# A change to a kernel

A Trainium2 kernel in Tile for eight cores. Each change is traced through the code before it is run; then its result is given, and at the end why.

## The inputs

From the reference program:

~~~python
kernel_name = 'mk_macaron_d1_jaxref_r8_a635c9'
~~~

The reference program's inputs, by name, type and shape, before any split over the cores:

~~~text
L0_attn_x: bfloat16 [4, 512, 128]
L0_attn_W_qkv: bfloat16 [128, 384]
L0_attn_b_qkv: bfloat16 [384]
L0_attn_W_proj: bfloat16 [128, 128]
L0_attn_b_proj: bfloat16 [128]
L0_ffn_Wqkv: bfloat16 [6, 128, 3072]
L0_ffn_q_scale: bfloat16 [6, 64]
L0_ffn_k_scale: bfloat16 [6, 64]
L0_ffn_Wo: bfloat16 [6, 1024, 128]
L0_ffn_ln_g: bfloat16 [6, 128]
L0_ffn_ln_b: bfloat16 [6, 128]
L0_ffn_W1: bfloat16 [6, 128, 682]
L0_ffn_b1: bfloat16 [6, 682]
L0_ffn_W2: bfloat16 [6, 341, 128]
L0_ffn_b2: bfloat16 [6, 128]
~~~

## The kernel

This version passes the check below. Parts that the changes do not touch are left out, as marked.

~~~python
import math
from contextlib import ExitStack
import ml_dtypes
import numpy as np
import concourse.bass as bass
from concourse import mybir
from concourse.libnrt import PhysicalAddress
from concourse.kernels.custom_comms.subchip_allgather import plan
F32 = mybir.dt.float32
BF16 = mybir.dt.bfloat16
ACT = mybir.ActivationFunctionType
ALU = mybir.AluOpType
DEPTH = 6
NEG = -1e30
T = 256
# ... lines 16 to 21 stand in the diff
    return np.ascontiguousarray(a).astype(ml_dtypes.bfloat16)
def _consts():
    p = np.arange(128)
    c = {}
    c["ident"] = np.eye(128)
    c["cmat"] = np.eye(128) - 1.0 / 128
# ... lines 28 to 65 left out
        par.append(np.concatenate([m, ko.reshape(128, 1024)], axis=1))
    return c, np.concatenate(par, axis=0)
def _rot():
# ... lines 69 to 72 left out
    bs = (half + 0.4 * 64) / (1.4 * 64)
    sc = bs[None, :].astype(np.float64) ** ((t - 256) / 16)[:, None]
    tabs = np.stack([np.cos(fr) * sc, np.sin(fr) * sc, np.cos(fr) / sc, np.sin(fr) / sc])
    tabs = tabs.transpose(2, 0, 1).reshape(32, 4, 2, 2, 128)
# ... lines 77 to 83 stand in the diff
        self.refs = {}
    def op(self, eng, dur, fn, reads=(), writes=(), alloc=(), tab=None, mode="f", after=(), low=0.0):
        k = len(self.ops)
        deps = {}
        for nm in reads:
# ... lines 89 to 91 left out
        for nm, lat in after:
            for q in self.last.get(nm, ()):
                deps[q] = max(deps.get(q, 0.0), lat)
        banks = set()
        for nm in list(reads) + list(writes):
            if nm in self.refs:
                banks.add(nm)
        for nm, tag in alloc:
            self.refs[nm] = dict(tag=tag, n=0, bank=None)
# ... lines 101 to 107 stand in the diff
            if nm not in writes:
                self.last[nm] = [k]
        return k
    def join(self, name, parts):
# ... lines 112 to 116 left out
    def run(self, banks, warm):
        ops = self.ops
# ... lines 119 to 123 left out
        prio = [0.0] * n
        for k in range(n - 1, -1, -1):
            prio[k] = ops[k]["dur"] + max((l + prio[q] for q, l in succ[k]), default=0.0) - ops[k]["low"]
        free_at = {t: [(0.0, b) for b in bl] for t, bl in banks.items()}
        eng_free = dict(PE=0.0, ACT=0.0, DVE=0.0, PL=0.0)
        mode, tab = "f", "L"
# ... lines 130 to 134 left out
        while rdy:
            best = None
            cand = []
            for k, t in rdy.items():
# ... lines 139 to 141 left out
                if o["alloc"]:
# ... lines 143 to 145 left out
                    for tag, c in need.items():
                        if len(free_at[tag]) < c:
                            ok = False
                            break
                        st = max(st, sorted(z[0] for z in free_at[tag])[c - 1])
                if not ok:
# ... lines 152 to 162 stand in the diff
            if e == "PE":
# ... lines 164 to 181 stand in the diff
                ft, b = lst.pop(0)
                free_at[tag] = lst
                self.refs[nm]["bank"] = b
            fin = st + o["dur"]
# ... lines 186 to 192 stand in the diff
                if left[nm] == 0:
                    r = self.refs[nm]
                    free_at[r["tag"]].append((rel[nm], r["bank"]))
            for q, l in succ[k]:
                o2 = ops[q]
                o2["t"] = max(o2.get("t", 0.0), fin + l)
# ... lines 199 to 205 left out
def kernel(tc, ins, outs):
    nc = tc.nc
    with ExitStack() as es:
        cp = es.enter_context(tc.sbuf_pool(name="const", bufs=1))
        wk = es.enter_context(tc.sbuf_pool(name="work", bufs=2))
        ps = es.enter_context(tc.psum_pool(name="psum", bufs=1))
        _build(tc, nc, ins, outs, cp, wk, ps)
def _build(tc, nc, ins, outs, cp, wk, ps):
# ... lines 214 to 220 stand in the diff
        PE.matmul(out, lhsT, rhs, start=start, stop=stop, skip_group_check=True)
    def pe(cols):
        return cols * 0.00051 + 0.003
    def act(cols, psum=True):
        return (cols + (61 if psum else 112)) / 1200.0
    def dve(cols, acc=1):
        return 0.066 + cols / 960.0 / acc
# ... lines 228 to 234 left out
    call = np.concatenate([cst[k] for k in order], axis=1)
# ... lines 236 to 238 left out
    csb = cp.tile([128, early], BF16, name="csb")
# ... lines 240 to 245 left out
    for st in range(2):
# ... lines 247 to 249 left out
    for st in range(2):
# ... lines 251 to 263 left out
        off, n = offs[k]
        return csb[:, off:off + n] if off < early else csb2[:, off - early:off - early + n]
    ident, cmat, jmat, jblk = C("ident"), C("cmat"), C("jmat"), C("jblk")
# ... lines 267 to 279 left out
    vt = []
# ... lines 281 to 284 left out
    wraw, wv, wo, w2, w1r = [], [], [], [], []
    def load(l):
        t = wk.tile([128, 2048], BF16, name="wraw", tag="wraw", bufs=2)
        nc.sync.dma_start(out=t[:], in_=ins["L0_ffn_Wqkv"][l][:, 0:2048])
        wraw.append(t)
        t = cp.tile([128, 1024], BF16, name=f"wv{l}")
        nc.sync.dma_start(out=t[:], in_=ins["L0_ffn_Wqkv"][l][:, 2048:3072])
        wv.append(t)
# ... lines 293 to 299 stand in the diff
        nc.sync.dma_start(out=t[:, 0:2, :], in_=ins["L0_ffn_W2"][l][0:256, :].rearrange("(c p) n -> p c n", p=128))
        nc.sync.dma_start(out=t[0:85, 2, :], in_=ins["L0_ffn_W2"][l][256:341, :])
        w2.append(t)
# ... lines 303 to 317 left out
    tabs, b1t, w1g, wqk = {}, {}, {}, {}
    MC = [(0, 128), (128, 128), (256, 85)]
# ... lines 320 to 324 left out
    vec = cp.tile([128, 3, 6], F32, name="vec")
# ... lines 326 to 331 left out
    sps = banks["o"][1][:, 0:24].rearrange("p (a l) -> p a l", a=4)
    for i in range(4):
        mm(sps[:, i, :], srep[0:6, i].rearrange("l r f -> l (r f)"), ident[0:6, 0:6])
    svec = cp.tile([128, 4, 6], F32, name="svec")
    V.tensor_copy(svec[:], sps)
    snv = cp.tile([128, 4, 6], F32, name="snv")
# ... lines 338 to 344 stand in the diff
        for s in range(2):
# ... lines 346 to 357 stand in the diff
        def f1():
            bp = S(nm)
            for i in range(6):
                off, n = MC[i % 3]
                off += 341 * (i // 3)
                mm(bp[0:n, i:i + 1], w1r[l][:, off:off + n], lnb[:, l:l + 1], True, False)
                mm(bp[0:n, i:i + 1], b1all[0:6, off:off + n], ident[0:6, l:l + 1], False, True)
        def f2():
            bp = S(nm)
# ... lines 367 to 377 stand in the diff
                for s in range(2):
# ... lines 379 to 388 stand in the diff
    def send_next(cc, sem, st, dsts, src):
        for arm in tc.SwitchCoreId([POOL], n=128):
            me = plan(2, 0)[arm.pa.phys]
            if neighbours(me, st)[0]:
                w = me.writes[1 - me.rank]
                pa = PhysicalAddress.from_phys(w.dst)
                dst = dsts[st if me.rank == 0 else 1]
                cc.remote_dma(dst, src, remote_sem=cc.sems[sem + (0 if me.rank == 0 and st == 0 else 1)], pid=pa.pnc, routing_id=pa.rid, dma_engine_mask=w.engines)
    def recv_all(cc, items):
        for arm in tc.SwitchCoreId([POOL], n=128):
            me = plan(2, 0)[arm.pa.phys]
            for sem, dsts in items:
# ... lines 401 to 403 left out
    def swap_pair(cc, sem, dst, src):
        for arm in tc.SwitchCoreId([POOL], n=128):
# ... lines 406 to 408 left out
            cc.remote_dma(dst, src, remote_sem=cc.sems[sem], pid=pa.pnc, routing_id=pa.rid, dma_engine_mask=w.engines)
            cc.wait_inc(cc.sems[sem], 8, acquire=[dst])
    NS = 14
    def semof(call, l, i):
# ... lines 413 to 415 left out
    def msg(cc, call, l, i, st, dsts, src, reads, key):
        S.op("PL", 0.35, lambda: send_next(cc, semof(call, l, i), st, dsts, src()), reads=reads, writes=[f"{key}.{st}"])
    def halo(key, st):
        return [(f"{key}.0", HALO)] if st == 1 else []
    xt = {}
    def newx():
        return wk.tile([128, B], F32, name="x", tag="x", bufs=8)
    def shifted(k, st, xname, h, hkey):
        box = {}
        def f0():
            box["xs"] = wk.tile([128, B], BF16, name="xs", tag="xs", bufs=4)
            V.tensor_copy(box["xs"][0:64, :], xt[xname][0:64, :])
        S.op("DVE", 0.135, f0, reads=[xname], writes=[k + "xs0"])
        S.op("ACT", act(127, False), lambda: A.copy(box["xs"][64:128, 1:B], xt[xname][64:128, 0:B - 1]), reads=[xname, k + "xs0"], writes=[k + "xs1"])
        S.op("DVE", 0.069, lambda: V.tensor_copy(box["xs"][64:128, 0:1], h[64:128, :]), reads=[k + "xs0"], writes=[k + "xs2"], after=halo(hkey, st))
        S.join(k + "xs", [k + "xs0", k + "xs1", k + "xs2"])
# ... lines 432 to 443 stand in the diff
        S.op("ACT", act(n), f2, reads=[k + "v"], writes=[k + "lv"], tab="L")
        def f3():
            box["rs"] = wk.tile([128, n], F32, name="lnrs", tag=f"lnrs{n}")
            A.activation(box["rs"][:], box["lv"][:], ACT.Exp, scale=-0.5)
        S.op("ACT", act(n, False), f3, reads=[k + "lv"], writes=[k + "rs"], tab="L")
        return box
    def attn_layer(cc, call, l, st, xin):
        k = f"a{call}.{l}.{st}."
        kh = f"h{call}.{l}."
# ... lines 453 to 462 stand in the diff
                    V.tensor_copy(d, sr)
            S.op("ACT" if hf else "DVE", act(512) if hf else dve(512), f, reads=[k + f"V{hf}"], writes=[k + f"v{hf}"])
# ... lines 465 to 478 stand in the diff
                    mm(S(kg + "J")[:, 0:256], jblk, W[g, "sq"][:, s].rearrange("p z t -> p (z t)"), s == 0, s == 1)
            S.op("PE", 2 * pe(256), f, reads=[kg + "sq"], writes=[kg + "J"], alloc=[(kg + "J", "o")])
            def f(g=g, kg=kg):
                W[g, "ln"] = wk.tile([128, 256], F32, name="lns", tag="lns", bufs=3)
                A.activation(W[g, "ln"][:], S(kg + "J")[:, 0:256], ACT.Ln, scale=float(2.0 ** 24), bias=tinyb[:])
            S.op("ACT", act(256), f, reads=[kg + "J"], writes=[kg + "ln"], tab="L")
            def f(g=g, kg=kg):
                W[g, "rn"] = wk.tile([128, 1, 2 * B], BF16, name="rn", tag="rn", bufs=3)
                A.activation(W[g, "rn"][:, 0, :], W[g, "ln"][:], ACT.Exp, scale=-0.5, bias=l2b[:])
# ... lines 488 to 494 stand in the diff
                def f(g=g, kind=kind):
                    W[g, kind] = wk.tile([128, 2, 2, B], BF16, name="ab"[kind] * 2, tag="ab"[kind] * 2, bufs=3)
                    V.tensor_tensor(W[g, kind][:], W[g, "xh"][:], tabs[call, l][:, kind, st], ALU.mult)
                S.op("DVE", dve(512, 2), f, reads=[kg + "xh", f"tab{call}.{l}"], writes=[kg + f"m{kind}"])
            def f(g=g):
                W[g, "qk"] = wk.tile([128, 2, 2, B], BF16, name=f"qk{st}{g}", bufs=1)
                for s in range(2):
                    V.tensor_tensor(W[g, "qk"][:, s], W[g, 0][:, s], W[g, 1][:, 1 - s], ALU.add)
            S.op("DVE", 2 * dve(256, 2), f, reads=[kg + "m0", kg + "m1"], writes=[kg + "qk"])
            def f(g=g):
                W[g, "khs"] = wk.tile([128, 2, 32], BF16, name=f"khs{g}", bufs=2)
                G.tensor_copy(W[g, "khs"][:], W[g, "qk"][:, :, 1, B - 32:B])
            S.op("PL", 0.18, f, reads=[kg + "qk"], writes=[kg + "khs"])
# ... lines 508 to 515 left out
            def f(g=g, kg=kg):
                qk = W[g, "qk"]
                for r in range(4):
                    mm(S(kg + f"S{r}")[:, 0:160], ident, msk[st], True, False)
                for s in range(2):
                    for hb in range(2):
                        for r in range(4):
                            pr = slice(32 * r, 32 * r + 32)
                            if hb == 0:
                                mm(S(kg + f"S{r}")[:, 0:128], qk[pr, s, 1, :], qk[pr, s, 0, :], False, s == 1)
# ... lines 526 to 532 stand in the diff
                        W[g, "pt"] = wk.tile([128, 4, 160], BF16, name="pt", tag="pt", bufs=3)
                    A.activation(W[g, "pt"][:, r, :], S(kg + f"S{r}")[:, 0:160], ACT.Exp, scale=8.0)
                S.op("ACT", act(160), f, reads=[kg + f"S{r}"] + ([kg + "pt0"] if r else []), writes=[kg + f"pt{r}"], tab="L")
            def f(g=g, kg=kg):
                ot = S(kg + "O")[:, 0:260].rearrange("p (r d) -> p r d", r=4)
                pt = W[g, "pt"]
                vh = rv[l, st][:].rearrange("p (h d) -> p h d", h=16)
                for r in range(4):
                    mm(ot[:, r, :], pt[:, r, 0:128], vt[st][:, 4 * g + r, :], r == 0, False)
                for r in range(4):
                    mm(ot[0:32, r, :], pt[:, r, 128:160], vh[:, 4 * g + r, :], False, True)
            S.op("PE", 8 * pe(65) + 0.11, f, reads=[kg + f"pt{r}" for r in range(4)] + [k + "v"], writes=[kg + "O"], alloc=[(kg + "O", "o")], mode="c",
                 after=halo(kh + "v", st))
            def f(g=g, kg=kg):
                W[g, "rd"] = wk.tile([128, 4, 1], F32, name="rd", tag="rd", bufs=4)
                V.reciprocal(W[g, "rd"][:], S(kg + "O")[:, 0:260].rearrange("p (r d) -> p r d", r=4)[:, :, 64:65])
            S.op("DVE", 0.09, f, reads=[kg + "O"], writes=[kg + "rd"])
            def f(g=g, kg=kg):
                ot = S(kg + "O")[:, 0:260].rearrange("p (r d) -> p r d", r=4)
                W[g, "om"] = wk.tile([128, 4, 64], BF16, name="om", tag="om", bufs=4)
                V.tensor_tensor(W[g, "om"][:], ot[:, :, 0:64], W[g, "rd"][:].to_broadcast([128, 4, 64]), ALU.mult)
            S.op("DVE", dve(256), f, reads=[kg + "O", kg + "rd"], writes=[kg + "om"])
            def f(g=g, kg=kg):
# ... lines 556 to 562 stand in the diff
            S.op("DVE", dve(256, 2), f, reads=[kg + "T"], writes=[kg + "oT"])
# ... lines 564 to 570 stand in the diff
            V.tensor_tensor(xt[xm][:], S(k + "y")[:, 0:B], xt[xin][:], ALU.add)
        S.op("DVE", dve(B), f, reads=[k + "y", xin], writes=[xm])
        msg(cc, call, l, 5, st, [rm[l, 0][64:128, :], rm[l, 1][64:128, :]], lambda: xt[xm][64:128, B - 1:B], [xm], kh + "m")
        return xm
    def ffn_layer(cc, call, l, st, xin):
        k = f"f{call}.{l}.{st}."
        bx = shifted(k, st, xin, rm[l, st], f"h{call}.{l}.m")
        bl = ln(k, [k + "xs"], lambda: bx["xs"][:])
# ... lines 579 to 592 stand in the diff
            for i in range(3):
                n = MC[i][1]
                A.activation(W["gl"][0:n, i, :], S(k + "G")[0:n, B * i:B * i + B], ACT.Gelu, bias=b1t[l][0:n, 3 + i:4 + i])
        S.op("ACT", 3 * act(B), f, reads=[k + "G", f"b1t{l}"], writes=[k + "gl"], tab="G")
        def f():
            for i in range(3):
                n = MC[i][1]
                V.scalar_tensor_tensor(W["u"][0:n, i, :], S(k + "A")[0:n, B * i:B * i + B], b1t[l][0:n, i:i + 1], W["gl"][0:n, i, :], ALU.add, ALU.mult)
        S.op("DVE", 3 * dve(B), f, reads=[k + "A", k + "gl"], writes=[k + "u"])
        def f():
# ... lines 603 to 609 stand in the diff
            V.scalar_tensor_tensor(xt[xo][:], S(k + "z")[:, 0:B], vec[:, 2, l:l + 1], xt[xin][:], ALU.add, ALU.add)
        S.op("DVE", dve(B), f, reads=[k + "z", xin], writes=[xo])
        return xo
    X = [cp.tile([128, B], F32, name=f"X{st}") for st in range(2)]
    def macaron_ffn(cc, call, Xn):
        items = []
        for l in range(DEPTH):
            for i, bufs in [(6, rx), (4, rv), (5, rm)]:
                sl = slice(0, 32) if i == 4 else slice(64, 128)
                items.append((semof(call, l, i), [bufs[l, 0][sl, :], bufs[l, 1][sl, :]]))
            for g in range(4):
                items.append((semof(call, l, g), [rk[l, 0, g][:, 0:64], rk[l, 1, g][:, 0:64]]))
        S.op("PL", 2.0, lambda: recv_all(cc, items), reads=Xn, writes=[f"recv{call}"])
        cur = []
        for st in range(2):
            k = f"n{call}.{st}."
            box = {}
            def f(st=st, box=box):
                box["xb"] = wk.tile([128, B], BF16, name="xb", tag="xb")
                V.tensor_copy(box["xb"][:], X[st][:])
            S.op("DVE", 0.135, f, reads=[Xn[st]], writes=[k + "xb"])
            bl = ln(k, [k + "xb"], lambda box=box: box["xb"][:])
            def f(k=k, bl=bl):
                xt[k + "x"] = newx()
                V.tensor_tensor(xt[k + "x"][:], S(k + "y")[:, 0:B], bl["rs"][:], ALU.mult)
            S.op("DVE", dve(B), f, reads=[k + "y", k + "rs"], writes=[k + "x"])
            cur.append(k + "x")
        for l in range(DEPTH):
            for st in range(2):
                msg(cc, call, l, 6, st, [rx[l, 0][64:128, :], rx[l, 1][64:128, :]], lambda nm=cur[st]: xt[nm][64:128, B - 1:B], [cur[st], f"recv{call}"], f"h{call}.{l}.x")
            if call == 0:
                def f(l=l):
                    if l + 1 < DEPTH:
                        load(l + 1)
                    else:
                        nc.sync.dma_start(out=wag[:], in_=ins["L0_attn_W_qkv"][:, :])
                        nc.sync.dma_start(out=wpj[:], in_=ins["L0_attn_W_proj"][:, :])
                        nc.sync.dma_start(out=bag[:], in_=ins["L0_attn_b_qkv"][:].rearrange("(o n) -> o n", o=1))
                        nc.sync.dma_start(out=bpj[:], in_=ins["L0_attn_b_proj"][:].rearrange("(o n) -> o n", o=1))
                        nc.sync.dma_start(out=csb2[:], in_=cdram[:, early:late])
                S.op("PL", 0.0, f, reads=[cur[0]], writes=[f"load{l + 1}"])
                if l + 1 < DEPTH:
                    S.last[f"wready{l + 1}"] = S.last[f"load{l + 1}"]
            mids = [attn_layer(cc, call, l, st, cur[st]) for st in range(2)]
            if call == 0 and l + 1 < DEPTH:
                S.pending = l + 1
                prep_after(l + 1)
            if call == 0 or l + 1 < DEPTH:
                nl = (call, l + 1) if l + 1 < DEPTH else (1, 0)
                mktabs(*nl, after=[f"a{call}.{l}.0.0.m0"])
            cur = [ffn_layer(cc, call, l, st, mids[st]) for st in range(2)]
        out = []
        for st in range(2):
            nm = f"X{call}.{st}"
            S.op("DVE", dve(B), lambda st=st, c=cur[st]: V.scalar_tensor_tensor(X[st][:], xt[c][:], 0.5, X[st][:], ALU.mult, ALU.add), reads=[cur[st], Xn[st]], writes=[nm])
            out.append(nm)
        return out
    def prep_after(l):
        n0 = len(S.ops)
# ... lines 669 to 673 left out
    def global_attn(cc, Xn):
        dt_, ko_, wp_, br_, kg_, qg_ = {}, {}, {}, {}, {}, {}
        def f():
            dt_["t"] = wk.tile([128, 16, 128], BF16, name="dtab", tag="wraw")
            nc.sync.dma_start(out=dt_["t"][:], in_=cdram[:, late:o].rearrange("p (h c) -> p h c", h=16))
            ko_["t"] = wk.tile([128, 4, 256], BF16, name="kaugo", bufs=1)
            nc.sync.dma_start(out=ko_["t"][:], in_=pdram[bass.ds((pid & 1) * 128, 128), 160:1184].rearrange("p (g c) -> p g c", g=4))
            wp_["t"] = wk.tile([128, 2, 16, 32], BF16, name="wpad", bufs=1)
            G.memset(wp_["t"][:], 0.0)
            G.tensor_copy(wp_["t"][:, :, :, 0:8], wag[:, 0:256].rearrange("k (z h d) -> k z h d", z=2, h=16))
            br_["t"] = wk.tile([1, 2, 16, 32], BF16, name="brow", bufs=1)
            G.memset(br_["t"][:], 0.0)
            G.tensor_copy(br_["t"][:, :, :, 0:8], bag[:, 0:256].rearrange("k (z h d) -> k z h d", z=2, h=16))
        S.op("PL", 4.0, f, reads=[f"a0.{DEPTH - 1}.0.1.khs", f"load{DEPTH}"], writes=["gset"])
        gb = cp.tile([128, 9], F32, name="gb")
        def f():
            bp = S("gbp")
            for z in range(2):
# ... lines 692 to 698 stand in the diff
            k = f"g{st}."
            box = {}
            def f(st=st, box=box):
                box["xb"] = wk.tile([128, B], BF16, name="xb", tag="xb")
                V.tensor_copy(box["xb"][:], X[st][:])
            S.op("DVE", 0.135, f, reads=[Xn[st]], writes=[k + "xb"])
            bl = ln(k, [k + "xb"], lambda box=box: box["xb"][:])
            S.op("DVE", dve(B), lambda st=st, k=k, bl=bl: V.tensor_tensor(xnk[:, B * st:B * st + B], S(k + "y")[:, 0:B], bl["rs"][:], ALU.mult), reads=[k + "y", k + "rs"], writes=[k + "xn"])
        S.join("xnk", ["g0.xn", "g1.xn"])
        S.op("PL", 0.4, lambda: swap_pair(cc, nsem - 2, xno[:], xnk[:]), reads=["xnk"], writes=["xsw"])
# ... lines 709 to 711 left out
        vg = cp.tile([128, 4, 16, 9], BF16, name="vg")
        G.memset(vg[:, :, :, 8:9], 1.0)
        def f():
            kg_["t"] = wk.tile([128, 4, 2, T], BF16, name="kg", tag="wraw")
            qg_["t"] = wk.tile([128, 4, T], BF16, name="qg", bufs=1)
        def proj(z, g, w):
# ... lines 718 to 720 left out
            def f1():
                if not kg_:
                    f()
                dst = qg_["t"][:, g, :] if z == 0 else kg_["t"][:, g, w, :]
                aug = qaug if z == 0 else (kaug[:, g, :] if w == 0 else ko_["t"][:, g, :])
                V.scalar_tensor_tensor(dst, S(nm)[:, 0:T], gb[:, 4 * z + g:4 * z + g + 1], aug, ALU.add, ALU.add)
            S.op("DVE", dve(T), f1, reads=[nm, "gb"], writes=[nm + "s"])
        def vblk(kb):
            nm = f"gv{kb}"
            def f1():
                mm(S(nm)[:, 0:128], xns[kb // 2][:, 128 * (kb % 2):128 * (kb % 2) + 128], wag[:, 256:384], True, False)
                mm(S(nm)[:, 0:128], onerow[:], bag[0:1, 256:384], False, True)
            S.op("PE", 2 * pe(128), f1, reads=[xr[kb // 2], "gset"], writes=[nm], alloc=[(nm, "p")])
            S.op("DVE", dve(128), lambda: V.tensor_copy(vg[:, kb, :, 0:8], S(nm)[:, 0:128].rearrange("p (h d) -> p h d", h=16)), reads=[nm], writes=[nm + "s"])
        first = [True]
        pvn = []
        for w in range(2):
            for g in range(4):
                if w == 0:
                    proj(0, g, 0)
                proj(1, g, w)
# ... lines 742 to 774 stand in the diff
            bx = {}
            def f1(st=st, bx=bx):
                ov = S("og")[:, 144 * st:144 * st + 144].rearrange("p (h d) -> p h d", h=16)
                bx["om"] = wk.tile([128, 128], BF16, name="ogm", tag="ogm")
                rd = wk.tile([128, 16, 1], F32, name="rdg", tag="rdg")
                V.reciprocal(rd[:], ov[:, :, 8:9])
                V.tensor_tensor(bx["om"][:].rearrange("p (h d) -> p h d", h=16), ov[:, :, 0:8], rd[:].to_broadcast([128, 16, 8]), ALU.mult)
            S.op("DVE", 0.55, f1, reads=["og"], writes=[k + "m"])
            S.op("PE", pe(128), lambda k=k, bx=bx: PE.transpose(S(k + "t")[:, 0:64].bitcast(BF16), bx["om"][:], ident), reads=[k + "m"], writes=[k + "t"], alloc=[(k + "t", "p")])
            def f1(k=k, bx=bx):
                bx["oT"] = wk.tile([128, 128], BF16, name="ogT", tag="ogT")
                V.tensor_copy(bx["oT"][:], S(k + "t")[:, 0:64].bitcast(BF16))
            S.op("DVE", 0.14, f1, reads=[k + "t"], writes=[k + "T"])
            S.op("PE", pe(128), lambda k=k, bx=bx: mm(S(k + "y")[:, 0:128], wpj[:], bx["oT"][:]), reads=[k + "T"], writes=[k + "y"], alloc=[(k + "y", "p")])
            S.op("DVE", dve(128), lambda k=k, st=st: V.scalar_tensor_tensor(X[st][:], S(k + "y")[:, 0:128], gb[:, 8:9], X[st][:], ALU.add, ALU.add), reads=[k + "y", Xn[st]], writes=[f"Xg{st}"])
# ... lines 790 to 792 left out
    nsem = (2 if TWO_SETS else 1) * NS * DEPTH + 2
    E = mybir.EngineType
    with tc.collective(replica_groups=[list(range(8))], shared_outs=shared, sems=nsem) as cc, \
            tc.manual_schedule(engines={E.Activation, E.PE, E.DVE}):
        mine = cp.tile([128, 256], BF16, name="mine")
# ... lines 798 to 804 stand in the diff
        Xn = macaron_ffn(cc, 0, ["Xi0", "Xi1"])
        Xn = global_attn(cc, Xn)
        Xn = macaron_ffn(cc, 1, Xn)
        for st in range(2):
            bx = {}
            def f(st=st, bx=bx):
# ... lines 811 to 817 stand in the diff
        cc.wait_inc(cc.sems[nsem - 1], 16, acquire=[every[:]])
    for b in range(4):
        for st in range(2):
            eng = (nc.sync, nc.scalar)[st]
            eng.dma_start(out=outs[0][b, 256 * st:256 * st + 256].rearrange("(q p) c -> p q c", q=2),
                          in_=every[:, 2 * b:2 * b + 2, 128 * st:128 * st + 128])
~~~

## The check

Each version is built for the chip and then run in the instruction-level simulator with its race detector on. The run must end, and the outputs must be finite and agree with the reference within bounds. A version can fail by a data race, a semaphore race, a deadlock, NaN or inf, wrong values, a read of memory that it has not written, or a refusal by the build. The simulator fills memory that was never written with NaN and refuses most reads of bytes that still belong to an earlier tile. Tile gives a tile its slot at its first write; tiles of one tag take their slots in the order in which the code first writes them, while other ready work may be reordered; a deadlock over slots is found when the kernel is built. The race detector takes semaphore waits and drains, with what follows from them, as order. Queue order serves between TensorE's matmuls and transposes, except in the row-tile case below; on another engine it does not order a compute instruction's write after an earlier compute instruction's read, whatever the distance. It also counts as data races, when nothing orders them, two engines on one PSUM bank and 32-partition quadrant, reads included; two matmuls from different row tiles of one tiling mode into one bank and quadrant; and two Pool instructions in which different Q7 cores both read or both write the same 16 partitions, the cores being counted from each operand's start partition. A wait on an engine's compute instruction covers its earlier compute instructions. Most reads of SBUF or PSUM bytes last written under another tensor's name are refused, padding included.

## Change 1, to the kernel above

~~~diff
--- before.py
+++ after.py
@@ -16,6 +16,7 @@
 LNEXP = "natural_log_exp_and_others"
 GELU = "gelu_and_others"
 TWO_SETS = False
+VP, FP = "p", "o"
 def input_shard_spec():
     return {}
 def _bf(a):
@@ -77,7 +78,9 @@
     tabs = np.tile(tabs, (4, 1, 1, 1, 1)).transpose(3, 0, 1, 2, 4)
     return np.ascontiguousarray(tabs.reshape(256, 4 * T)).astype(np.float32)
 class Sched:
-    CAP = {"p": 2, "s": 4, "o": 2}
+    dry = False
+    TWAIT = 0.8
+    WIN = 0.06
     LAT = {("PE", "PE"): 0.0, ("DVE", "DVE"): 0.13, ("ACT", "ACT"): 0.15, ("PL", "PL"): 0.05}
     def __init__(self):
         self.ops, self.last = [], {}
@@ -101,7 +104,7 @@
             banks.add(nm)
         for nm in banks:
             self.refs[nm]["n"] += 1
-        self.ops.append(dict(eng=eng, dur=dur, fn=fn, deps=deps, alloc=list(alloc), banks=banks, tab=tab, mode=mode, low=low))
+        self.ops.append(dict(eng=eng, dur=dur, fn=fn, deps=deps, alloc=list(alloc), banks=banks, tab=tab, mode=mode, low=low, nm=(list(writes) + [a[0] for a in alloc] + [""])[0]))
         for nm in writes:
             self.last[nm] = [k]
         for nm, tag in alloc:
@@ -152,11 +155,11 @@
                     continue
                 eff = st
                 if o["tab"] and o["tab"] != tab:
-                    eff += 1.28 if st - t < 0.8 else 0.0
+                    eff = max(t, eng_free["ACT"] + 1.28) if st - t < self.TWAIT else st
                 cand.append((eff, k, st))
             assert cand, "scheduler is stuck"
             m = min(c[0] for c in cand)
-            best = max((c for c in cand if c[0] <= m + 0.06), key=lambda c: prio[c[1]])
+            best = max((c for c in cand if c[0] <= m + self.WIN), key=lambda c: prio[c[1]])
             _, k, st = best
             o = ops[k]
             e = o["eng"]
@@ -164,18 +167,19 @@
                 gap = st - eng_free["PE"]
                 if gap > 0.33:
                     pick = None
-                    for tag, lst in free_at.items():
-                        for (ft, b) in lst:
+                    for tag in ("o", "p"):
+                        for (ft, b) in free_at[tag]:
                             if ft <= eng_free["PE"] + 0.01:
                                 pick = b
-                    if pick is not None:
+                    if pick is not None and not self.dry:
                         warm(pick, min(8, int((gap - 0.05) / 0.27)))
                 if o["mode"] != mode:
                     st += 0.11
                     mode = o["mode"]
             if o["tab"] and o["tab"] != tab:
                 tab = o["tab"]
-                self.load(tab)
+                if not self.dry:
+                    self.load(tab)
                 st = max(st, eng_free["ACT"] + 1.28)
             for nm, tag in o["alloc"]:
                 lst = sorted(free_at[tag], key=lambda z: z[0])
@@ -186,7 +190,9 @@
             eng_free[e] = fin
             del rdy[k]
             order.append(k)
-            o["fn"]()
+            if not self.dry:
+                o["fn"]()
+            o["st"], o["fin"] = st, fin
             for nm in o["banks"]:
                 left[nm] -= 1
                 rel[nm] = max(rel[nm], fin + 0.12)
@@ -214,7 +220,11 @@
     V, A, G, PE = nc.vector, nc.scalar, nc.gpsimd, nc.tensor
     POOL = mybir.EngineType.Pool
     B = 128
-    banks = {t: [ps.tile([128, 512], F32, name=f"{t}{i}") for i in range(c)] for t, c in Sched.CAP.items()}
+    banks = {t: [ps.tile([128, 512], F32, name=f"{t}{i}")[:] for i in range(2)] for t in "po"}
+    sbank = [ps.tile([128, 512], F32, name=f"s{i}") for i in range(4)]
+    for r in range(4):
+        banks[f"s{r}"] = [sbank[r][:, 0:160], sbank[r][:, 160:320]]
+    banks["t"] = [sbank[r][:, 320:512] for r in range(4)]
     S = Sched()
     S.load = lambda tab: A.preload_act_table_set(LNEXP if tab == "L" else GELU)
     def mm(out, lhsT, rhs, start=True, stop=True):
@@ -293,7 +303,7 @@
         t = cp.tile([128, 8, 128], BF16, name=f"wo{l}")
         nc.sync.dma_start(out=t[:], in_=ins["L0_ffn_Wo"][l].rearrange("(c p) n -> p c n", p=128))
         wo.append(t)
-        t = wk.tile([128, 682], BF16, name="w1r")
+        t = cp.tile([128, 682], BF16, name=f"w1r{l}")
         nc.sync.dma_start(out=t[:], in_=ins["L0_ffn_W1"][l])
         w1r.append(t)
         t = cp.tile([128, 3, 128], BF16, name=f"w2{l}")
@@ -338,7 +348,7 @@
     V.tensor_scalar(snv[:], sps, -1.0, None, ALU.mult)
     def warm(bank, n):
         for _ in range(n):
-            mm(bank[:], ident, csb[:, 0:512])
+            mm(bank, ident, csb[:, 0:512])
     def prep(l):
         wp_ = cp.tile([128, 2, 4, 2, 4, 32], BF16, name=f"wqk{l}")
         wqk[l] = wp_
@@ -346,12 +356,9 @@
             def f(s=s):
                 src = wraw[l][:].rearrange("k (m r s f) -> k m r s f", r=4, s=2, f=32)
                 dst = wp_[:].rearrange("k z g s r f -> k (z g) s r f")
-                V.tensor_copy(dst[:, :, s], src[:, :, :, s, :])
-            S.op("DVE", dve(1024, 2), f, writes=[f"wqk{l}.{s}"], low=40 * (l > 0))
+                (V if l == 0 else G).tensor_copy(dst[:, :, s], src[:, :, :, s, :])
+            S.op("PL" if l else "DVE", 1.1 if l else dve(1024, 2), f, writes=[f"wqk{l}.{s}"], low=40 * (l > 0))
         S.join(f"wqk{l}", [f"wqk{l}.0", f"wqk{l}.1"])
-        wg = cp.tile([128, 682], BF16, name=f"w1g{l}")
-        w1g[l] = wg
-        S.op("DVE", dve(682, 2), lambda: V.tensor_scalar(wg[:], w1r[l][:], vec[:, 0, l:l + 1], None, ALU.mult), writes=[f"w1g{l}"], low=40 * (l > 0))
         bt = cp.tile([128, 6], F32, name=f"b1t{l}")
         b1t[l] = bt
         nm = f"b1p{l}"
@@ -367,11 +374,12 @@
             for i in (0, 3):
                 V.tensor_copy(bt[:, i:i + 2], bp[:, i:i + 2])
                 V.tensor_copy(bt[0:85, i + 2:i + 3], bp[0:85, i + 2:i + 3])
-        S.op("PE", 0.9, f1, writes=[nm], alloc=[(nm, "o")], low=40 * (l > 0))
+        S.op("PE", 0.9, f1, writes=[nm], alloc=[(nm, "t")], low=40 * (l > 0))
         S.op("DVE", 0.28, f2, reads=[nm], writes=[f"b1t{l}"], low=40 * (l > 0))
     def mktabs(call, l, after):
         tb = wk.tile([128, 2, 2, 2, 2, B], BF16, name="tab")
         tabs[call, l] = tb
+        first = (call, l) == (0, 0)
         names = []
         for z in range(2):
             for kind in range(2):
@@ -379,10 +387,10 @@
                     def f(z=z, kind=kind, s=s):
                         src = rot[:, 2 * z + kind, :].rearrange("p (a t) -> p a t", a=2)
                         sc = (svec if kind == 0 or s == 0 else snv)[:, 2 * z + s, l:l + 1]
-                        V.tensor_scalar(tb[:, kind, :, s, z, :], src, sc, None, ALU.mult)
+                        (V if first else G).tensor_scalar(tb[:, kind, :, s, z, :], src, sc, None, ALU.mult)
                     nm = f"tab{call}.{l}.{z}{kind}{s}"
                     names.append(nm)
-                    S.op("DVE", 0.263, f, writes=[nm], after=[(a, 0.1) for a in after], low=40 * (l > 0 or call > 0))
+                    S.op("DVE" if first else "PL", 0.263 if first else 0.5, f, writes=[nm], after=[(a, 0.1) for a in after], low=40 * (l > 0 or call > 0))
         S.join(f"tab{call}.{l}", names)
     def neighbours(me, st):
         return (st == 0 or me.rank == 0), (st == 1 or me.rank == 1)
@@ -432,12 +440,12 @@
         return box
     def ln(k, rd, get, n=B):
         box = {}
-        S.op("PE", pe(n), lambda: mm(S(k + "y")[:, 0:n], cmat, get()), reads=rd, writes=[k + "y"], alloc=[(k + "y", "p")])
+        S.op("PE", pe(n), lambda: mm(S(k + "y")[:, 0:n], cmat, get()), reads=rd, writes=[k + "y"], alloc=[(k + "y", "t")])
         def f1():
             box["sq"] = wk.tile([128, n], BF16, name="lnsq", tag=f"lnsq{n}")
             A.activation(box["sq"][:], S(k + "y")[:, 0:n], ACT.Square)
         S.op("ACT", act(n), f1, reads=[k + "y"], writes=[k + "sq"])
-        S.op("PE", pe(n), lambda: mm(S(k + "v")[:, 0:n], jmat, box["sq"][:]), reads=[k + "sq"], writes=[k + "v"], alloc=[(k + "v", "o")])
+        S.op("PE", pe(n), lambda: mm(S(k + "v")[:, 0:n], jmat, box["sq"][:]), reads=[k + "sq"], writes=[k + "v"], alloc=[(k + "v", "t")])
         def f2():
             box["lv"] = wk.tile([128, n], F32, name="lnlv", tag=f"lnlv{n}")
             A.activation(box["lv"][:], S(k + "v")[:, 0:n], ACT.Ln, bias=epsb[:])
@@ -453,10 +461,10 @@
         bx = shifted(k, st, xin, rx[l, st], kh + "x")
         W = {}
         def vproj(hf):
-            S.op("PE", pe(512), lambda: mm(S(k + f"V{hf}")[:], bx["xs"][:], wv[l][:, 512 * hf:512 * hf + 512]),
-                 reads=[k + "xs"], writes=[k + f"V{hf}"], alloc=[(k + f"V{hf}", "s")])
+            S.op("PE", pe(512), lambda: mm(S(k + f"V{hf}"), bx["xs"][:], wv[l][:, 512 * hf:512 * hf + 512]),
+                 reads=[k + "xs"], writes=[k + f"V{hf}"], alloc=[(k + f"V{hf}", VP)])
             def f():
-                d, sr = vt[st][:, 8 * hf:8 * hf + 8, 0:64], S(k + f"V{hf}")[:].rearrange("p (h d) -> p h d", h=8)
+                d, sr = vt[st][:, 8 * hf:8 * hf + 8, 0:64], S(k + f"V{hf}").rearrange("p (h d) -> p h d", h=8)
                 if hf:
                     A.copy(d, sr)
                 else:
@@ -465,14 +473,14 @@
         for g in range(4):
             kg = k + f"{g}."
             def f(g=g, kg=kg):
-                t = S(kg + "P")[:].rearrange("p (s z t) -> p s z t", z=2, s=2)
+                t = S(kg + "P").rearrange("p (s z t) -> p s z t", z=2, s=2)
                 for z in range(2):
                     for s in range(2):
                         mm(t[:, s, z, :], wqk[l][:, z, g, s].rearrange("k r f -> k (r f)"), bx["xs"][:])
             S.op("PE", 4 * pe(B), f, reads=[k + "xs", f"wqk{l}"], writes=[kg + "P"], alloc=[(kg + "P", "p")])
             def f(g=g, kg=kg):
                 W[g, "sq"] = wk.tile([128, 2, 2, B], BF16, name="sq", tag="sq", bufs=4)
-                A.activation(W[g, "sq"][:].rearrange("p s z t -> p (s z t)"), S(kg + "P")[:], ACT.Square)
+                A.activation(W[g, "sq"][:].rearrange("p s z t -> p (s z t)"), S(kg + "P"), ACT.Square)
             S.op("ACT", act(512), f, reads=[kg + "P"], writes=[kg + "sq"])
             def f(g=g, kg=kg):
                 for s in range(2):
@@ -488,7 +496,7 @@
             S.op("ACT", act(256, False), f, reads=[kg + "ln"], writes=[kg + "rn"], tab="L")
             def f(g=g, kg=kg):
                 W[g, "xh"] = wk.tile([128, 2, 2, B], BF16, name="xh", tag="xh", bufs=3)
-                t = S(kg + "P")[:].rearrange("p (s c) -> p s c", s=2)
+                t = S(kg + "P").rearrange("p (s c) -> p s c", s=2)
                 V.scalar_tensor_tensor(W[g, "xh"][:].rearrange("p s z t -> p s (z t)"), W[g, "rn"][:].to_broadcast([128, 2, 2 * B]), 1e12, t, ALU.min, ALU.mult)
             S.op("DVE", dve(512), f, reads=[kg + "P", kg + "rn"], writes=[kg + "xh"])
             for kind in range(2):
@@ -526,7 +534,7 @@
                             else:
                                 mm(S(kg + f"S{r}")[:, 128:160], rk[l, st, g][pr, 32 * s:32 * s + 128], qk[pr, s, 0, 0:32], False, s == 1)
             S.op("PE", 4 * pe(160) + 2 * pe(160) + 0.11, f, reads=[kg + "qk"], writes=[kg + f"S{r}" for r in range(4)],
-                 alloc=[(kg + f"S{r}", "s") for r in range(4)], mode="r", after=halo(kh + f"k{g}", st))
+                 alloc=[(kg + f"S{r}", f"s{r}") for r in range(4)], mode="r", after=halo(kh + f"k{g}", st))
             for r in range(4):
                 def f(g=g, r=r, kg=kg):
                     if r == 0:
@@ -556,7 +564,7 @@
                 t = S(kg + "T")[:, 0:128].bitcast(BF16).rearrange("p (i t) -> p i t", i=2)
                 for i in range(2):
                     PE.transpose(t[:, i, :], W[g, "om"][:, 2 * i:2 * i + 2, :].rearrange("p r d -> p (r d)"), ident)
-            S.op("PE", 2 * pe(B), f, reads=[kg + "om"], writes=[kg + "T"], alloc=[(kg + "T", "o")])
+            S.op("PE", 2 * pe(B), f, reads=[kg + "om"], writes=[kg + "T"], alloc=[(kg + "T", "t")])
             def f(g=g, kg=kg):
                 W[g, "oT"] = wk.tile([128, 2, B], BF16, name="oT", tag="oT", bufs=8)
                 V.tensor_copy(W[g, "oT"][:], S(kg + "T")[:, 0:128].bitcast(BF16).rearrange("p (i t) -> p i t", i=2))
@@ -564,7 +572,7 @@
         def f():
             for i in range(8):
                 mm(S(k + "y")[:, 0:B], wo[l][:, i, :], W[i // 2, "oT"][:, i % 2, :], i == 0, i == 7)
-        S.op("PE", 8 * pe(B), f, reads=[k + f"{g}.oT" for g in range(4)], writes=[k + "y"], alloc=[(k + "y", "o")])
+        S.op("PE", 8 * pe(B), f, reads=[k + f"{g}.oT" for g in range(4)], writes=[k + "y"], alloc=[(k + "y", "t")])
         xm = k + "xm"
         def f():
             xt[xm] = newx()
@@ -579,14 +587,14 @@
         W = {}
         def f():
             W["xn"] = wk.tile([128, B], BF16, name="xn", tag="xn", bufs=3)
-            V.tensor_tensor(W["xn"][:], S(k + "y")[:, 0:B], bl["rs"][:], ALU.mult)
+            V.scalar_tensor_tensor(W["xn"][:], S(k + "y")[:, 0:B], vec[:, 0, l:l + 1], bl["rs"][:], ALU.mult, ALU.mult)
         S.op("DVE", dve(B), f, reads=[k + "y", k + "rs"], writes=[k + "xn"])
         for nm, o0 in (("G", 341), ("A", 0)):
             def f(nm=nm, o0=o0):
                 for i in range(3):
                     off, n = MC[i]
-                    mm(S(k + nm)[0:n, B * i:B * i + B], w1g[l][:, o0 + off:o0 + off + n], W["xn"][:])
-            S.op("PE", 3 * pe(B), f, reads=[k + "xn", f"w1g{l}"], writes=[k + nm], alloc=[(k + nm, "s")])
+                    mm(S(k + nm)[0:n, B * i:B * i + B], w1r[l][:, o0 + off:o0 + off + n], W["xn"][:])
+            S.op("PE", 3 * pe(B), f, reads=[k + "xn"], writes=[k + nm], alloc=[(k + nm, FP)])
         def f():
             W["gl"] = wk.tile([128, 3, B], BF16, name="gl", tag="gl")
             W["u"] = wk.tile([128, 3, B], BF16, name="u", tag="u")
@@ -603,7 +611,7 @@
             for i in range(3):
                 n = MC[i][1]
                 mm(S(k + "z")[:, 0:B], w2[l][0:n, i, :], W["u"][0:n, i, :], i == 0, i == 2)
-        S.op("PE", 3 * pe(B), f, reads=[k + "u"], writes=[k + "z"], alloc=[(k + "z", "o")])
+        S.op("PE", 3 * pe(B), f, reads=[k + "u"], writes=[k + "z"], alloc=[(k + "z", "t")])
         xo = k + "xo"
         def f():
             xt[xo] = newx()
@@ -692,7 +700,7 @@
                 for g in range(4):
                     mm(bp[:, 4 * z + g:4 * z + g + 1], br_["t"][0:1, z, 4 * g:4 * g + 4, :].rearrange("k h d -> k (h d)"), one[0:1, :])
             mm(bp[:, 8:9], bpj[0:1, :], one[0:1, :])
-        S.op("PE", 0.5, f, reads=["gset"], writes=["gbp"], alloc=[("gbp", "o")])
+        S.op("PE", 0.5, f, reads=["gset"], writes=["gbp"], alloc=[("gbp", "t")])
         S.op("DVE", 0.08, lambda: V.tensor_copy(gb[:], S("gbp")[:, 0:9]), reads=["gbp"], writes=["gb"])
         xnk = cp.tile([128, T], BF16, name="xnk")
         for st in range(2):
@@ -742,33 +750,33 @@
                 if g == 0:
                     vblk(2 * w)
                     vblk(2 * w + 1)
-                nms = [f"gs{w}{g}{r}" for r in range(4)]
-                def f1(w=w, g=g, nms=nms):
-                    for kb in range(2):
-                        for r in range(4):
-                            pr = slice(32 * r, 32 * r + 32)
-                            mm(S(nms[r])[:, T * kb:T * kb + T], kg_["t"][pr, g, w, 128 * kb:128 * kb + 128], qg_["t"][pr, g, :], kb == 0, True)
-                    if w == 0:
-                        for r in range(4):
-                            for kb in range(2):
-                                c0 = T * kb + 128 * kb
-                                mm(S(nms[r])[:, c0:c0 + 128], ident, dt_["t"][:, 4 * g + r, :], False, True)
-                S.op("PE", 2 * pe(T) + (8 * pe(128) if w == 0 else 0) + 0.11, f1, reads=[f"gp0{g}0s", f"gp1{g}{w}s"], writes=nms, alloc=[(nm, "s") for nm in nms], mode="r")
-                for r in range(4):
-                    pb = {}
-                    def f1(nm=nms[r], pb=pb):
-                        pb["t"] = wk.tile([128, 2, T], BF16, name="pg", tag="sq", bufs=4)
-                        A.activation(pb["t"][:].rearrange("p a t -> p (a t)"), S(nm)[:], ACT.Exp, scale=1.0 / math.sqrt(8.0))
-                    S.op("ACT", act(512), f1, reads=[nms[r]], writes=[nms[r] + "p"], tab="L")
-                    def f2(w=w, g=g, r=r, pb=pb):
-                        h = 4 * g + r
-                        for kb in range(2):
-                            for qb in range(2):
-                                mm(S("og")[:, 144 * qb + 9 * h:144 * qb + 9 * h + 9], pb["t"][:, kb, 128 * qb:128 * qb + 128], vg[:, 2 * w + kb, h, :], first[0], w == 1 and kb == 1)
-                                first[0] = False
-                    al = [("og", "o")] if not pvn else []
-                    S.op("PE", 4 * 0.06, f2, reads=[nms[r] + "p", f"gv{2 * w}s", f"gv{2 * w + 1}s"] + ([] if al else ["og"]), writes=["og"], alloc=al)
-                    pvn.append(1)
+                for kb in range(2):
+                    for rp in range(2):
+                        hs = (2 * rp, 2 * rp + 1)
+                        nm = f"gs{w}{g}{kb}{rp}"
+                        def f1(w=w, g=g, kb=kb, hs=hs):
+                            for r in hs:
+                                pr = slice(32 * r, 32 * r + 32)
+                                mm(sbank[r][:, 0:T], kg_["t"][pr, g, w, 128 * kb:128 * kb + 128], qg_["t"][pr, g, :], True, w == 1)
+                            if w == 0:
+                                for r in hs:
+                                    mm(sbank[r][:, 128 * kb:128 * kb + 128], ident, dt_["t"][:, 4 * g + r, :], False, True)
+                        S.op("PE", pe(T) + (2 * pe(128) if w == 0 else 0) + 0.11, f1, reads=[f"gp0{g}0s", f"gp1{g}{w}s"], writes=[nm],
+                             alloc=[(nm + f"{r}{c}", f"s{r}") for r in hs for c in "ab"], mode="r")
+                        for r in hs:
+                            pb = {}
+                            def f1(r=r, pb=pb):
+                                pb["t"] = wk.tile([128, T], BF16, name="pg", tag="pg", bufs=4)
+                                A.activation(pb["t"][:], sbank[r][:, 0:T], ACT.Exp, scale=1.0 / math.sqrt(8.0))
+                            S.op("ACT", act(256), f1, reads=[nm, nm + f"{r}a", nm + f"{r}b"], writes=[nm + f"{r}p"], tab="L")
+                            def f2(w=w, g=g, r=r, kb=kb, pb=pb):
+                                h = 4 * g + r
+                                for qb in range(2):
+                                    mm(S("og")[:, 144 * qb + 9 * h:144 * qb + 9 * h + 9], pb["t"][:, 128 * qb:128 * qb + 128], vg[:, 2 * w + kb, h, :], first[0], w == 1 and kb == 1)
+                                    first[0] = False
+                            al = [("og", "o")] if not pvn else []
+                            S.op("PE", 2 * 0.06, f2, reads=[nm + f"{r}p", f"gv{2 * w}s", f"gv{2 * w + 1}s"] + ([] if al else ["og"]), writes=["og"], alloc=al)
+                            pvn.append(1)
         res = []
         for st in range(2):
             k = f"go{st}"
@@ -798,7 +806,7 @@
         for st in range(2):
             def f(st=st):
                 PE.transpose(S(f"xt{st}")[:, 0:64].bitcast(BF16), xtm[:, st, :], ident)
-            S.op("PE", 0.1, f, writes=[f"xt{st}"], alloc=[(f"xt{st}", "o")])
+            S.op("PE", 0.1, f, writes=[f"xt{st}"], alloc=[(f"xt{st}", "t")])
             S.op("DVE", 0.2, lambda st=st: V.tensor_copy(X[st][:], S(f"xt{st}")[:, 0:64].bitcast(BF16)), reads=[f"xt{st}"], writes=[f"Xi{st}"])
         prep(0)
         mktabs(0, 0, ())
@@ -811,7 +819,7 @@
                 bx["xb"] = wk.tile([128, B], BF16, name="xb", tag="xb")
                 V.tensor_copy(bx["xb"][:], X[st][:])
             S.op("DVE", 0.135, f, reads=[Xn[st]], writes=[f"fx{st}"])
-            S.op("PE", 0.1, lambda st=st, bx=bx: PE.transpose(S(f"ft{st}")[:, 0:64].bitcast(BF16), bx["xb"][:], ident), reads=[f"fx{st}"], writes=[f"ft{st}"], alloc=[(f"ft{st}", "o")])
+            S.op("PE", 0.1, lambda st=st, bx=bx: PE.transpose(S(f"ft{st}")[:, 0:64].bitcast(BF16), bx["xb"][:], ident), reads=[f"fx{st}"], writes=[f"ft{st}"], alloc=[(f"ft{st}", "t")])
             S.op("DVE", 0.2, lambda st=st: V.tensor_copy(mine[:, 128 * st:128 * st + 128], S(f"ft{st}")[:, 0:64].bitcast(BF16)), reads=[f"ft{st}"], writes=[f"mine{st}"])
         S.run(banks, warm)
         cc.remote_dma_broadcast_einops(every[:], mine[:], remote_sem=cc.sems[nsem - 1], repeat="R p f -> S p R f")
~~~

### Trace

**Step 1. Hunks in order.**
- New globals `VP, FP = "p", "o"`. `CAP` goes; `dry`, `TWAIT`, `WIN` come. Each op record gains `nm`.
- `run` changes its table-switch estimate, restricts `warm` to tags o and p, and guards `load` and `fn` with `dry`.
- `banks`: p and o stay two full banks each. Four `sbank[r]` are cut into two 160-column halves (tags s0..s3) and one 192-column piece (tag t).
- `w1r` moves to the const pool. `w1g` goes, its scale moving into `xn`. `prep` copies and `mktabs` move to Pool for later layers.
- b1p, ln y and v, T, attention y, z, gbp, xt and ft move to tag t. V moves to p, G and A to o, S to s0..s3.
- Global attention computes pairs of heads per key block in `sbank[r][:, 0:T]`, with a new tag pg, bufs 4.

**Step 2. Bank and column count.** There are 2 + 2 + 4 = 8 tiles of 2 KiB, which is all of PSUM. The halves are 0:160, 160:320 and 320:512, and 512 fp32 fill one bank. Largest uses: y, v, z and T take 128 columns of 192; gbp 9, b1p 6; J 256, O 260 and G/A 384 in full o banks; P and V 512 in p. The widest T is `[:, 0:128].bitcast(BF16)`, starting at word 320, which is aligned. Nothing leaves its piece.

**Step 3. Does `start=True` in one piece destroy a sum in another?** The Trainium skill says on its PSUM page that a first matmul clears the written bits of the whole bank in the quadrants touched, but not data. So only a sum still open across ops could be harmed.
- S opens four banks with `mm(S(kg + f"S{r}")[:, 0:160], ident, msk[st], True, False)` and finishes within the same `f`.
- Attention y runs i = 0..7 in one `f`; z runs i = 0..2; b1p closes each column in two adjacent matmuls.
- gs starts bank r and, for w=0, adds the `dt_` table in the same `f1`.
- og stays open across ops, but it holds a whole o bank.

One op's matmuls are issued together, so no foreign start falls inside a group. Finished sums keep their data.

**Step 4. Two engines on one bank.** ACT may read `sbank[1][:, 0:160]` while PE writes `sbank[1][:, 320:448]`. All pieces are views of one tile, and dependencies between two engines are kept per bank within a tensor. That costs overlap; it leaves no unordered pair across engines.

**Step 5. Row tiles in one bank.** S matmuls with `pr = slice(32 * r, 32 * r + 32)` always go to bank r, and the two halves of bank r both see row tile r. Matmuls with small K now share these banks through tag t.
- b1p uses `b1all[0:6, ...]`, row tile 0, possibly in bank 2. Before it comes `w1r[l][:, off:off + n]` with K = 128, spanning all row tiles. After its last one, any S begins with the K = 128 `ident` matmuls. Neither is a wait or a drain, so in the check neither orders that pair.
- gbp has nine K = 1 matmuls and no full-height one. A later gs needs `gp..s`, which needs `gb`, hence gbp complete. An earlier S is different: if the scheduler puts gbp directly behind a layer-5 S, and gives it bank 1, 2 or 3, row tile 0 follows row tile 32r with only queue order.

An exp of that bank emitted earlier removes it. Whether adjacency happens depends on modelled times, some in omitted lines. This is possible, not certain.

**Step 6. Global attention indices.** For w=0, g=0, kb=0, rp=0: hs=(0,1), and allocations `gs00000a`, `b` and `gs00001a`, `b` take both halves of s0 and s1, covering columns 0:256. The `dt_` table goes to `128 * kb`, columns 0:128. For kb=1 it goes to 128:256, which matches the former `T * kb + 128 * kb` less T. The last trip, w=1, g=3, kb=1, rp=1, adds no `dt_` table and stops with `w == 1`. `f2` uses `vg[:, 2 * w + kb, h, :]`, as before. The chain through "og" keeps `first[0]` on the first op. Exp reads `nm`, a and b, so the halves are freed after it. The values agree.

**Step 7. Can pg deadlock?** The fifth exp needs the first `f2` done. PE would block if a gs needing exp 2n−4 were emitted before `f2` number 2n−8. gs5 needs exp 6, hence `f2` 2. Between gs4 and gs5 the model must run two exps at 0.264, leaving PE room for `f2` at 0.12. An older `f2` also carries the longer remaining chain, so its priority rises with lag. A jam looks unlikely, but the margin is narrow.

**Step 8. Does the scheduler get stuck on slots?** G and A both use o. A frees only after `gl`, so A0 and A1 holding both banks before a G would stick. G and A become ready together, and G has the longer path through `gl`, so G is taken first and frees after Gelu. y waits for v, both in t; two streams hold at most two y of four slots, while T and z free through DVE alone. P needs J, and J frees after Ln. No cycle is found.

**Step 9. Feed-forward scale.** `w1g` was `w1r` scaled per partition by `vec[:, 0, l:l + 1]`. That factor now multiplies `xn` on the same contraction index. The operands are one PSUM tensor, an SBUF scalar and an SBUF tensor, legal on VectorE. b1p still uses unscaled `w1r`.

G for layer l+1 reads `w1r[l + 1]`, and its former `w1g` dependency is gone. It follows the attention of that layer through `xn`, which needs `wqk{l}`, made after the load; Tile adds the DMA wait.

**Step 10. Pool moves.** `prep` copies `wraw` to `wqk`, SBUF to SBUF; `mktabs` reads `rot`, `svec` and `snv`, all SBUF. No PSUM operand reaches Pool. All start at partition 0 on 128 partitions, so each Q7 core keeps its own sixteen.

**Step 11. Space.** `w1r` adds 6 × 1364 B and drops two work slots; `w1g` drops 6 × 1364 B; pg adds 4 × 512 B. The net is about −700 B.

**Step 12. Forecast.** No certain fault stands. The riskiest new access is the small-K work in tag t beside row-tiled S; gbp is likely safe unless it lands right behind an S. After that come slot jams from the new order. A pass is the likelier end, with a data race as the main alternative.

Verdict before the run: it passes the check (chance of passing: 60 in 100).

### Result

The version deadlocked.

~~~text
concourse.bass_interp.DeadlockException: Deadlock detected!
Tile tab_384 (needed by I-31672, InstTensorScalarPtr from kernel.py::390) is waiting for a slot of tag 'tab' (without tag= or offset=, a tile's tag is its name) of pool 'work' (bufs=2); all of that tag's slots are held by tab_378, tab_383.
Tile pg_21055 (needed by I-21056, InstActivation from kernel.py::770) is waiting for a slot of tag 'pg' (without tag= or offset=, a tile's tag is its name) of pool 'work' (bufs=4); all of that tag's slots are held by pg_21032, pg_21039, pg_21046, pg_21050.
If the tiles on a line above must be live at the same time, raise bufs= for their tag or give some of them another tag.
Core 0, ins I-21062, InstActivation from kernel.py::770 deadlocked waiting for instruction I-21056, InstActivation from kernel.py::770 to start in instruction I-21062
Core 0, ins I-21065, InstMatmult from kernel.py::231 deadlocked waiting for instruction I-21056, InstActivation from kernel.py::770 to complete in instruction I-21065
Core 0, ins I-21066, InstMatmult from kernel.py::231 deadlocked waiting for instruction I-21062, InstActivation from kernel.py::770 to complete in instruction I-21066
Core 0, ins I-21066, InstMatmult from kernel.py::231 deadlocked waiting for instruction I-21065, InstMatmult from kernel.py::231 to start in instruction I-21066
Core 0, ins I-21067, InstMatmult from kernel.py::231 deadlocked waiting for instruction I-21066, InstMatmult from kernel.py::231 to start in instruction I-21067
Core 0, ins I-21070, InstActivation from kernel.py::770 deadlocked waiting for instruction I-21062, InstActivation from kernel.py::770 to start in instruction I-21070
Core 0, ins I-21073, InstActivation from kernel.py::770 deadlocked waiting fo
~~~

## Trying a fix

Step 7 found it: `pg_21055` (I-21056) needs a slot held by `pg_21032`, `pg_21039`, `pg_21046` or `pg_21050`, while I-21065 on TensorE waits for I-21056, evidently ahead of the freeing `f2`. `tab_384` likely only waits behind. The schedule must order each exp after the fourth-last `f2`.

~~~diff
--- before.py
+++ after.py
@@ -769,5 +769,5 @@
                                 pb["t"] = wk.tile([128, T], BF16, name="pg", tag="pg", bufs=4)
                                 A.activation(pb["t"][:], sbank[r][:, 0:T], ACT.Exp, scale=1.0 / math.sqrt(8.0))
-                            S.op("ACT", act(256), f1, reads=[nm, nm + f"{r}a", nm + f"{r}b"], writes=[nm + f"{r}p"], tab="L")
+                            S.op("ACT", act(256), f1, reads=[nm, nm + f"{r}a", nm + f"{r}b"], writes=[nm + f"{r}p"], tab="L", after=[(v, 0.1) for v in pvn[-4:-3]])
                             def f2(w=w, g=g, r=r, kb=kb, pb=pb):
                                 h = 4 * g + r
@@ -776,6 +776,6 @@
                                     first[0] = False
                             al = [("og", "o")] if not pvn else []
-                            S.op("PE", 2 * 0.06, f2, reads=[nm + f"{r}p", f"gv{2 * w}s", f"gv{2 * w + 1}s"] + ([] if al else ["og"]), writes=["og"], alloc=al)
-                            pvn.append(1)
+                            S.op("PE", 2 * 0.06, f2, reads=[nm + f"{r}p", f"gv{2 * w}s", f"gv{2 * w + 1}s"] + ([] if al else ["og"]), writes=["og", nm + f"{r}v"], alloc=al)
+                            pvn.append(nm + f"{r}v")
         res = []
         for st in range(2):
~~~

Exp n is now emitted after `f2` n−4, and the `og` chain orders the earlier ones, so at most four `pg` tiles lack their emitted reader, whatever order the exps take. No space is added, and every new edge points to an earlier op, so no cycle arises. The emission order shifts, which may expose another slot jam in call 1, or the small-K race of Step 5 for `gbp`. Those hidden faults are the main weight against a pass. Chance of passing: 77 in 100.

The patched version failed with a data race.

~~~text
concourse.bass_interp.WorkerRaceCondition: Worker process crashed during simulation: 7 (exit code 1)
Worker 7 raised bass_rust.PsumBankConflict: PSUM bank conflict (core 6): PE WRITE(s2_109) and the earlier PE WRITE(s2_109) both use PSUM bank 6, partitions 0-31, and nothing orders them: the earlier instruction is PE instruction #3836 and engine PE is only synchronized with PE instructions through #3816. PSUM collision: two Tensor Engine matmuls from different row tiles (stationary operands at SBUF partitions 0 and 64, tiling mode 32x128) write the same PSUM bank quadrant (partitions 0-127 and 0-127) without ordering. The PE array runs different row tiles of one tiling mode concurrently; on tr [cut]
[cut]
~~~

### A second try, on top of the first

The slot jam is gone: this run got as far as simulation, and a second fault that the deadlock hid now shows. Two TensorE writes to `s2_109`, from row tiles 0 and 64, share bank 6; the earlier is #3836, and PE is synchronized only through #3816. The message is cut after that. Row tile 64 in `sbank[2]` at that stage is S with r = 2, `qk[pr, ...]`. Row tile 0 over 128 output partitions fits gbp, whose nine matmuls have K = 1. So the danger of Step 5 very likely occurred: change 1 moved gbp to tag t, and it and a layer-5 S met in that bank with only queue order. The repair can keep gbp out of banks that take row-tiled writes. Tag o holds only full-height groups.

~~~diff
--- before.py
+++ after.py
@@ -701,5 +701,5 @@
                     mm(bp[:, 4 * z + g:4 * z + g + 1], br_["t"][0:1, z, 4 * g:4 * g + 4, :].rearrange("k h d -> k (h d)"), one[0:1, :])
             mm(bp[:, 8:9], bpj[0:1, :], one[0:1, :])
-        S.op("PE", 0.5, f, reads=["gset"], writes=["gbp"], alloc=[("gbp", "t")])
+        S.op("PE", 0.5, f, reads=["gset"], writes=["gbp"], alloc=[("gbp", "o")])
         S.op("DVE", 0.08, lambda: V.tensor_copy(gb[:], S("gbp")[:, 0:9]), reads=["gbp"], writes=["gb"])
         xnk = cp.tile([128, T], BF16, name="xnk")
~~~

The o banks take J, O, G, A and og, whose stationary operands span 85 or 128 partitions, so no matmul at partition 32, 64 or 96 meets gbp there. Its nine columns fit, and DVE alone frees the bank, so the shared o slots should not jam. The emission order around layer 5 may shift a little. What weighs against a pass is b1p beside S, should no wait separate them, and faults in call 1. Chance of passing: 80 in 100.

The patched version passed the check.

The pass confirms both patches together: ordering each exp behind the fourth-last `f2` clears the jam, and moving gbp clears the race. The patched version was not run on a chip. It gives up one bank move of the change. The forecast's "span 85 or 128 partitions" is false for G and A: 85 counts columns there, and their contraction spans 128. "Tag o holds only full-height groups" overlooks `sps`, with K = 6; it is row tile 0, as `gbp` is. The list of users of tag o rests on the printed lines; the allocation in `proj` is left out. Tag `tab` stays uncounted.

## Why change 1 failed

Slots against a fixed order: `tc.manual_schedule` covers PE and Activation, and `run` chooses their order but counts only what `alloc` names, so a fifth live `pg` tile looked legal. Before the change tag `sq` was uncounted too; four exps of `act(512)`, 1.91 µs in the model, likely gave `f2` enough lead, against 1.06 for `act(256)`.

The second fault has its own rule, stated in the check: queue order serves between TensorE instructions except across row tiles, so two row tiles of one tiling mode in one bank and quadrant need more than queue order between them: a wait or an explicit drain. Before the change gbp used an o bank and the row-tiled S used s banks, so the two never shared one.

On a chip. The build stops while the instructions are being ordered, so no program exists and nothing reaches a chip.

The trace in hindsight. Step 7 asked the right question and its slot arithmetic holds, but it closed on "A jam looks unlikely". It took priority for protection, yet `best = max((c for c in cand if c[0] <= m + self.WIN), ...)` lets priority decide only among starts within 0.06; otherwise the earlier start wins. It compared engine times and left out that `f2` also waits for `gv...s` and for the serial "og" chain, while `gs` needs neither. Nothing enforced the margin.

Step 8 counted PSUM slots and no SBUF tags. Step 10 passed the move of `mktabs` to Pool without counting tag `tab`, whose two slots the message lists; the patched version passes with that code unchanged, so the wait there was not the fault.

Step 5 named the danger of gbp beside a row-tiled S, which the first patch very likely laid bare. Step 12 called gbp "safe unless it lands right behind an S" and made a race the main alternative to a pass; the slot jam that it ranked behind both came first, and a race came next.

To carry over. When a change splits work into smaller ops under a hand-made engine order, check that the ordering code respects the slots of every rotating SBUF tag, by a count or by edges such as the first patch adds, and not only PSUM banks. A margin in modelled time does not bound the slots. When small-K matmuls move into banks that take row-tiled writes, look for an order that does not depend on the schedule, or keep the two in different banks.
